# Attention pipeline semaphores given a starting count, with their waits renumbered, and a first-group FFN wait dropped

A Trainium2 kernel in raw Bass, reviewed for correctness before it was run.

## The reference

~~~python
import numpy as np
import jax
import jax.numpy as jnp
def _softmax(x, axis=-1):
    return jax.nn.softmax(x, axis=axis)
def _gelu(x):
    return jax.nn.gelu(x, approximate=True)
def _silu(x):
    return jax.nn.silu(x)
def _sigmoid(x):
    return jax.nn.sigmoid(x)
def _layernorm(x, axis=-1, eps=1e-05):
    m = jnp.mean(x, axis=axis, keepdims=True)
    v = jnp.var(x, axis=axis, keepdims=True)
    return (x - m) / jnp.sqrt(v + eps)
def _scatter_add(tgt, idx, src, axis=0):
    return tgt.at[idx].add(src)
def _segment_sum(src, seg, n):
    return jax.ops.segment_sum(src, seg, n)
kernel_name = 'mk_macaron_d1_jaxref_r8_7cb82f'
def setup_inputs(seed: int=0):
    np.random.seed(seed)
    _w = jnp.asarray
    def _L0_attn_setup():
        import jax, jax.numpy as jnp
        import numpy as np
        DIM = 128
        HEADS = 16
        HIDDEN = 512
        EPS_ATTN = 1e-06
        EPS_LN = 1e-05
        def layer_norm(x, g, b):
            mu = jnp.mean(x, axis=-1, keepdims=True)
            var = jnp.var(x, axis=-1, keepdims=True)
            return (x - mu) * jax.lax.rsqrt(var + EPS_LN) * g + b
        key = jax.random.key(seed)
        ks = jax.random.split(key, 8)
        s = 0.02
        return {'x': jax.random.normal(ks[0], (4, 512, DIM), jnp.float32), 'norm1_g': jnp.ones((DIM,), jnp.float32), 'norm1_b': jnp.zeros((DIM,), jnp.float32), 'qkv_w': jax.random.normal(ks[1], (3 * DIM, DIM), jnp.float32) * s, 'proj_w': jax.random.normal(ks[2], (DIM, DIM), jnp.float32) * s, 'proj_b': jnp.zeros((DIM,), jnp.float32), 'norm2_g': jnp.ones((DIM,), jnp.float32), 'norm2_b': jnp.zeros((DIM,), jnp.float32), 'fc1_w': jax.random.normal(ks[3], (HIDDEN, DIM), jnp.float32) * s, 'fc1_b': jnp.zeros((HIDDEN,), jnp.float32), 'fc2_w': jax.random.normal(ks[4], (DIM, HIDDEN), jnp.float32) * s, 'fc2_b': jnp.zeros((DIM,), jnp.float32)}
    _L0_attn_in = _L0_attn_setup()
    def _L0_ffn_setup():
        import jax, jax.numpy as jnp
        import numpy as np
        DIM = 128
        DEPTH = 6
        HEADS = 16
        DIM_HEAD = 64
        WINDOW = 32
        INNER = HEADS * DIM_HEAD
        DIM_INNER = int(DIM * 4 * 2 / 3)
        QK_SCALE = 8.0
        def shift_tokens(t):
            a, s = jnp.split(t, 2, -1)
            s = jnp.pad(s, ((0, 0), (1, 0), (0, 0)))[:, :-1]
            return jnp.concatenate([a, s], -1)
        def l2norm(t):
            return t / jnp.maximum(jnp.linalg.norm(t, axis=-1, keepdims=True), 1e-12)
        def rotate_half(x):
            x1, x2 = jnp.split(x, 2, -1)
            return jnp.concatenate([-x2, x1], -1)
        def rotary_tables(n):
            half = jnp.arange(0, DIM_HEAD, 2, dtype=jnp.float32)
            inv_freq = 1.0 / 10000.0 ** (half / DIM_HEAD)
            t = jnp.arange(n, dtype=jnp.float32)
            freqs = t[:, None] * inv_freq[None, :]
            freqs = jnp.concatenate([freqs, freqs], -1)
            base_scale = (half + 0.4 * DIM_HEAD) / (1.4 * DIM_HEAD)
            power = (t - n // 2) / (WINDOW // 2)
            scale = base_scale[None, :] ** power[:, None]
            scale = jnp.concatenate([scale, scale], -1)
            return (freqs, scale)
        def local_attention(q, k, v):
            b, h, n, d = q.shape
            w = WINDOW
            nw = n // w
            bq = q.reshape(b, h, nw, w, d)
            bk = k.reshape(b, h, nw, w, d)
            bv = v.reshape(b, h, nw, w, d)
            def look(t):
                p = jnp.pad(t, ((0, 0), (0, 0), (1, 0), (0, 0), (0, 0)))
                return jnp.concatenate([p[:, :, :nw], p[:, :, 1:]], axis=3)
            bk2, bv2 = (look(bk), look(bv))
            seq = jnp.arange(n).reshape(nw, w)
            seq_p = jnp.pad(seq, ((1, 0), (0, 0)), constant_values=-1)
            jt = jnp.concatenate([seq_p[:nw], seq_p[1:]], axis=1)
            it = seq[:, :, None]
            jb = jt[:, None, :]
            mask = (it < jb) | (it > jb + w) | (jb == -1)
            sim = jnp.einsum('bhwie,bhwje->bhwij', bq, bk2) * QK_SCALE
            sim = jnp.where(mask, -jnp.finfo(sim.dtype).max, sim)
            attn = jax.nn.softmax(sim, -1)
            out = jnp.einsum('bhwij,bhwje->bhwie', attn, bv2)
            return out.reshape(b, h, n, d)
        def attn_layer(x, Wqkv, qs, ksc, Wo):
            b, n, _ = x.shape
            qkv = x @ Wqkv
            q, k, v = jnp.split(qkv, 3, -1)
            sh = lambda t: t.reshape(b, n, HEADS, DIM_HEAD).transpose(0, 2, 1, 3)
            q, k, v = (sh(q), sh(k), sh(v))
            q = l2norm(q) * qs
            k = l2norm(k) * ksc
            freqs, scale = rotary_tables(n)
            cos, sin = (jnp.cos(freqs), jnp.sin(freqs))
            q = q * cos * scale + rotate_half(q) * sin * scale
            inv = 1.0 / scale
            k = k * cos * inv + rotate_half(k) * sin * inv
            out = local_attention(q, k, v)
            out = out.transpose(0, 2, 1, 3).reshape(b, n, INNER)
            return out @ Wo
        def ffn_layer(x, g, bln, W1, b1, W2, b2):
            mu = x.mean(-1, keepdims=True)
            var = ((x - mu) ** 2).mean(-1, keepdims=True)
            xn = (x - mu) / jnp.sqrt(var + 1e-05) * g + bln
            hg = xn @ W1 + b1
            a, gate = jnp.split(hg, 2, -1)
            return a * jax.nn.gelu(gate, approximate=False) @ W2 + b2
        key = jax.random.key(seed)
        ks = jax.random.split(key, 8)
        B, N = (2, 256)
        init = lambda k, shape: jax.random.normal(k, shape, jnp.float32) * 0.02
        return {'x': jax.random.normal(ks[0], (B, N, DIM), jnp.float32), 'Wqkv': init(ks[1], (DEPTH, DIM, 3 * INNER)), 'q_scale': jnp.ones((DEPTH, DIM_HEAD), jnp.float32), 'k_scale': jnp.ones((DEPTH, DIM_HEAD), jnp.float32), 'Wo': init(ks[2], (DEPTH, INNER, DIM)), 'ln_g': jnp.ones((DEPTH, DIM), jnp.float32), 'ln_b': jnp.zeros((DEPTH, DIM), jnp.float32), 'W1': init(ks[3], (DEPTH, DIM, 2 * DIM_INNER)), 'b1': jnp.zeros((DEPTH, 2 * DIM_INNER), jnp.float32), 'W2': init(ks[4], (DEPTH, DIM_INNER, DIM)), 'b2': jnp.zeros((DEPTH, DIM), jnp.float32)}
    _L0_ffn_in = _L0_ffn_setup()
    _d = {'L0_attn_x': _L0_attn_in['x'], 'L0_attn_norm1_g': _L0_attn_in['norm1_g'], 'L0_attn_norm1_b': _L0_attn_in['norm1_b'], 'L0_attn_qkv_w': _L0_attn_in['qkv_w'], 'L0_attn_proj_w': _L0_attn_in['proj_w'], 'L0_attn_proj_b': _L0_attn_in['proj_b'], 'L0_attn_norm2_g': _L0_attn_in['norm2_g'], 'L0_attn_norm2_b': _L0_attn_in['norm2_b'], 'L0_attn_fc1_w': _L0_attn_in['fc1_w'], 'L0_attn_fc1_b': _L0_attn_in['fc1_b'], 'L0_attn_fc2_w': _L0_attn_in['fc2_w'], 'L0_attn_fc2_b': _L0_attn_in['fc2_b'], 'L0_ffn_Wqkv': _L0_ffn_in['Wqkv'], 'L0_ffn_q_scale': _L0_ffn_in['q_scale'], 'L0_ffn_k_scale': _L0_ffn_in['k_scale'], 'L0_ffn_Wo': _L0_ffn_in['Wo'], 'L0_ffn_ln_g': _L0_ffn_in['ln_g'], 'L0_ffn_ln_b': _L0_ffn_in['ln_b'], 'L0_ffn_W1': _L0_ffn_in['W1'], 'L0_ffn_b1': _L0_ffn_in['b1'], 'L0_ffn_W2': _L0_ffn_in['W2'], 'L0_ffn_b2': _L0_ffn_in['b2']}
    _x0 = _d['L0_attn_x']
    _d['L0_attn_x'] = jax.random.normal(jax.random.fold_in(jax.random.key(seed), 1), (1, 2048, 128), dtype=_x0.dtype)
    del _x0
    return _d
def reference(L0_attn_x, L0_attn_norm1_g, L0_attn_norm1_b, L0_attn_qkv_w, L0_attn_proj_w, L0_attn_proj_b, L0_attn_norm2_g, L0_attn_norm2_b, L0_attn_fc1_w, L0_attn_fc1_b, L0_attn_fc2_w, L0_attn_fc2_b, L0_ffn_Wqkv, L0_ffn_q_scale, L0_ffn_k_scale, L0_ffn_Wo, L0_ffn_ln_g, L0_ffn_ln_b, L0_ffn_W1, L0_ffn_b1, L0_ffn_W2, L0_ffn_b2):
    def _L0_attn_ref(x, norm1_g, norm1_b, qkv_w, proj_w, proj_b, norm2_g, norm2_b, fc1_w, fc1_b, fc2_w, fc2_b):
        import jax, jax.numpy as jnp
        import numpy as np
        DIM = 128
        HEADS = 16
        HIDDEN = 512
        EPS_ATTN = 1e-06
        EPS_LN = 1e-05
        def layer_norm(x, g, b):
            mu = jnp.mean(x, axis=-1, keepdims=True)
            var = jnp.var(x, axis=-1, keepdims=True)
            return (x - mu) * jax.lax.rsqrt(var + EPS_LN) * g + b
        B, N, C = x.shape
        H = HEADS
        d = C // H
        h = layer_norm(x, norm1_g, norm1_b)
        qkv = jnp.einsum('bnc,oc->bno', h, qkv_w)
        qkv = qkv.reshape(B, N, 3, H, d)
        q = jnp.transpose(qkv[:, :, 0], (0, 2, 1, 3))
        k = jnp.transpose(qkv[:, :, 1], (0, 2, 1, 3))
        v = jnp.transpose(qkv[:, :, 2], (0, 2, 1, 3))
        q = jax.nn.elu(q) + 1.0
        k = jax.nn.elu(k) + 1.0
        kv = jnp.einsum('bhnd,bhne->bhde', k, v)
        ksum = jnp.sum(k, axis=2)
        z = 1.0 / (jnp.einsum('bhnd,bhd->bhn', q, ksum) + EPS_ATTN)
        attn_out = jnp.einsum('bhnd,bhde->bhne', q, kv) * z[..., None]
        attn_out = jnp.transpose(attn_out, (0, 2, 1, 3)).reshape(B, N, C)
        attn_out = jnp.einsum('bnc,oc->bno', attn_out, proj_w) + proj_b
        x = x + attn_out
        h = layer_norm(x, norm2_g, norm2_b)
        h = jax.nn.gelu(jnp.einsum('bnc,hc->bnh', h, fc1_w) + fc1_b, approximate=False)
        h = jnp.einsum('bnh,ch->bnc', h, fc2_w) + fc2_b
        return x + h
    def _L0_ffn_ref(x, Wqkv, q_scale, k_scale, Wo, ln_g, ln_b, W1, b1, W2, b2):
        import jax, jax.numpy as jnp
        import numpy as np
        DIM = 128
        DEPTH = 6
        HEADS = 16
        DIM_HEAD = 64
        WINDOW = 32
        INNER = HEADS * DIM_HEAD
        DIM_INNER = int(DIM * 4 * 2 / 3)
        QK_SCALE = 8.0
        def shift_tokens(t):
            a, s = jnp.split(t, 2, -1)
            s = jnp.pad(s, ((0, 0), (1, 0), (0, 0)))[:, :-1]
            return jnp.concatenate([a, s], -1)
        def l2norm(t):
            return t / jnp.maximum(jnp.linalg.norm(t, axis=-1, keepdims=True), 1e-12)
        def rotate_half(x):
            x1, x2 = jnp.split(x, 2, -1)
            return jnp.concatenate([-x2, x1], -1)
        def rotary_tables(n):
            half = jnp.arange(0, DIM_HEAD, 2, dtype=jnp.float32)
            inv_freq = 1.0 / 10000.0 ** (half / DIM_HEAD)
            t = jnp.arange(n, dtype=jnp.float32)
            freqs = t[:, None] * inv_freq[None, :]
            freqs = jnp.concatenate([freqs, freqs], -1)
            base_scale = (half + 0.4 * DIM_HEAD) / (1.4 * DIM_HEAD)
            power = (t - n // 2) / (WINDOW // 2)
            scale = base_scale[None, :] ** power[:, None]
            scale = jnp.concatenate([scale, scale], -1)
            return (freqs, scale)
        def local_attention(q, k, v):
            b, h, n, d = q.shape
            w = WINDOW
            nw = n // w
            bq = q.reshape(b, h, nw, w, d)
            bk = k.reshape(b, h, nw, w, d)
            bv = v.reshape(b, h, nw, w, d)
            def look(t):
                p = jnp.pad(t, ((0, 0), (0, 0), (1, 0), (0, 0), (0, 0)))
                return jnp.concatenate([p[:, :, :nw], p[:, :, 1:]], axis=3)
            bk2, bv2 = (look(bk), look(bv))
            seq = jnp.arange(n).reshape(nw, w)
            seq_p = jnp.pad(seq, ((1, 0), (0, 0)), constant_values=-1)
            jt = jnp.concatenate([seq_p[:nw], seq_p[1:]], axis=1)
            it = seq[:, :, None]
            jb = jt[:, None, :]
            mask = (it < jb) | (it > jb + w) | (jb == -1)
            sim = jnp.einsum('bhwie,bhwje->bhwij', bq, bk2) * QK_SCALE
            sim = jnp.where(mask, -jnp.finfo(sim.dtype).max, sim)
            attn = jax.nn.softmax(sim, -1)
            out = jnp.einsum('bhwij,bhwje->bhwie', attn, bv2)
            return out.reshape(b, h, n, d)
        def attn_layer(x, Wqkv, qs, ksc, Wo):
            b, n, _ = x.shape
            qkv = x @ Wqkv
            q, k, v = jnp.split(qkv, 3, -1)
            sh = lambda t: t.reshape(b, n, HEADS, DIM_HEAD).transpose(0, 2, 1, 3)
            q, k, v = (sh(q), sh(k), sh(v))
            q = l2norm(q) * qs
            k = l2norm(k) * ksc
            freqs, scale = rotary_tables(n)
            cos, sin = (jnp.cos(freqs), jnp.sin(freqs))
            q = q * cos * scale + rotate_half(q) * sin * scale
            inv = 1.0 / scale
            k = k * cos * inv + rotate_half(k) * sin * inv
            out = local_attention(q, k, v)
            out = out.transpose(0, 2, 1, 3).reshape(b, n, INNER)
            return out @ Wo
        def ffn_layer(x, g, bln, W1, b1, W2, b2):
            mu = x.mean(-1, keepdims=True)
            var = ((x - mu) ** 2).mean(-1, keepdims=True)
            xn = (x - mu) / jnp.sqrt(var + 1e-05) * g + bln
            hg = xn @ W1 + b1
            a, gate = jnp.split(hg, 2, -1)
            return a * jax.nn.gelu(gate, approximate=False) @ W2 + b2
        for i in range(DEPTH):
            x = attn_layer(shift_tokens(x), Wqkv[i], q_scale[i], k_scale[i], Wo[i]) + x
            x = ffn_layer(shift_tokens(x), ln_g[i], ln_b[i], W1[i], b1[i], W2[i], b2[i]) + x
        return x
    x = L0_attn_x
    x = x + 0.5 * _L0_ffn_ref(_layernorm(x, axis=-1), L0_ffn_Wqkv, L0_ffn_q_scale, L0_ffn_k_scale, L0_ffn_Wo, L0_ffn_ln_g, L0_ffn_ln_b, L0_ffn_W1, L0_ffn_b1, L0_ffn_W2, L0_ffn_b2)
    x = x + _L0_attn_ref(_layernorm(x, axis=-1), L0_attn_norm1_g, L0_attn_norm1_b, L0_attn_qkv_w, L0_attn_proj_w, L0_attn_proj_b, L0_attn_norm2_g, L0_attn_norm2_b, L0_attn_fc1_w, L0_attn_fc1_b, L0_attn_fc2_w, L0_attn_fc2_b)
    x = x + 0.5 * _L0_ffn_ref(_layernorm(x, axis=-1), L0_ffn_Wqkv, L0_ffn_q_scale, L0_ffn_k_scale, L0_ffn_Wo, L0_ffn_ln_g, L0_ffn_ln_b, L0_ffn_W1, L0_ffn_b1, L0_ffn_W2, L0_ffn_b2)
    return x
_drawn_inputs = setup_inputs
def setup_inputs(seed=0):
    import zlib
    import numpy as np
    out = dict(_drawn_inputs(seed))
    spreads = {'L0_attn_norm1_g': (1.0, 0.6),
     'L0_attn_norm1_b': (0.0, 0.8),
     'L0_attn_proj_b': (0.0, 0.463),
     'L0_attn_norm2_g': (1.0, 0.6),
     'L0_attn_norm2_b': (0.0, 2.0),
     'L0_attn_fc1_b': (0.0, 0.8),
     'L0_attn_fc2_b': (0.0, 0.488),
     'L0_ffn_q_scale': (1.0, 0.6),
     'L0_ffn_k_scale': (1.0, 0.6),
     'L0_ffn_ln_g': (1.0, 0.6),
     'L0_ffn_ln_b': (0.0, 0.8),
     'L0_ffn_b1': (0.0, 0.8),
     'L0_ffn_b2': (0.0, 0.1)}
    factors = {'L0_attn_qkv_w': 8.0,
     'L0_attn_proj_w': 8.0,
     'L0_ffn_W1': 3.649,
     'L0_ffn_W2': 3.584,
     'L0_attn_fc1_w': 2.785}
    for name, (base, spread) in spreads.items():
        noise = np.random.default_rng([zlib.crc32(name.encode()), seed]).standard_normal(out[name].shape)
        drawn = base * np.exp(spread * noise) if base else spread * noise
        out[name] = jnp.asarray(drawn.astype(out[name].dtype))
    for name, factor in factors.items():
        out[name] = (out[name] * factor).astype(out[name].dtype)
    return out
~~~

## The kernel before

This version passed the check below.

Parts that the change does not touch are left out, as marked.

~~~python
from contextlib import ExitStack
import numpy as np
import concourse.bass as bass
from concourse import mybir
F32 = mybir.dt.float32
BF16 = mybir.dt.bfloat16
I32 = mybir.dt.int32
ALU = mybir.AluOpType
ACT = mybir.ActivationFunctionType
AX = mybir.AxisListType
P = 128
NTOK = 2048
CH = 16
GT = 512
NG = NTOK // GT
DEPTH = 6
HEADS = 16
DH = 64
NP_ = HEADS // 2
WIN = 32
NW = P // WIN
DI = 341
FT = [(0, 114), (114, 114), (228, 113)]
MH = 8
EPS = 1e-5
QK_SCALE = 8.0
MASKED = -1.0e30
RSQRT_MAGIC = float(0x5F3759DF)
RAW, TQ, TK, SB, OB = 0, 2, 3, 4, 6
CEN, VAR, RB, HB, YB = 0, 1, 2, 3, 7
S_G, S_B, S_B2, S_B1A, S_B1G, NSMALL = 0, 1, 2, 3, 6, 9
M_G1, M_B1, M_PB, M_G2, M_B2, M_FC2B, M_FC1B, NMSMALL = 0, 1, 2, 3, 4, 5, 6, 10
def shape_constants():
# ... lines 34 to 41 left out
    rot = np.concatenate(
        [np.concatenate([cos, cos, -sin, sin], 1) * np.tile(s, 4) for s in (scale, 1.0 / scale)], 1)
    rot = rot.astype(np.float32).reshape(CH, P, 4 * DH).transpose(1, 0, 2)
    to_next = np.tile(base ** (P / (WIN // 2)), 4).astype(np.float32).reshape(P, 1)
    q, k = np.arange(P)[:, None] % WIN, np.arange(2 * WIN)[None, :]
# ... lines 47 to 51 left out
    return {
        "c_rot": np.ascontiguousarray(rot.reshape(P, CH * 4 * DH)),
        "c_next": to_next,
        "c_masks": np.ascontiguousarray(masks.reshape(P, 4 * WIN)),
# ... lines 56 to 59 left out
def build(nc, a, out):
    ctx = ExitStack()
    with ctx:
        def sb(name, shape, dt=F32):
            return ctx.enter_context(nc.sbuf_tensor(name, shape, dt))
        def sem(name):
            return ctx.enter_context(nc.semaphore(name))
        XR = sb("XR", [P, NTOK])
        XA = sb("XA", [P, NTOK + 1])
        XB = sb("XB", [P, NTOK + 1])
        ROT = sb("ROT", [P, CH, 4 * DH])
        NEXT = sb("NEXT", [P, 1])
        MASKF = sb("MASKF", [P, 2, 2 * WIN])
        MASK = sb("MASK", [P, 2, 2 * WIN], BF16)
        EYE = sb("EYE", [P, P])
        EYEB = sb("EYEB", [P, P], BF16)
        CENTER = sb("CENTER", [P, P])
        BLOCKS = sb("BLOCKS", [P, P])
        ONES = sb("ONES", [P, P])
        MEAN = sb("MEAN", [P, 1])
        WQKV = sb("WQKV", [P, 3 * HEADS * DH])
        WO = sb("WO", [P, NP_, P])
        QKS = sb("QKS", [P, 4 * DH])
        W1 = sb("W1", [P, 2 * DI])
        W2 = sb("W2", [P, 3, P])
        SMALL = sb("SMALL", [P, NSMALL])
        XS = sb("XS", [P, 2, P])
        RAWQK = sb("RAWQK", [P, 2, HEADS, DH])
        SQ = sb("SQ", [P, 2, HEADS, DH])
        SS = sb("SS", [P, 2 * HEADS])
        NX = sb("NX", [P, 2 * HEADS])
        NU = sb("NU", [P, 2 * HEADS])
        RN = sb("RN", [P, 2, HEADS])
        TAB = sb("TAB", [P, 4 * DH])
        QN = sb("QN", [P, 2, HEADS, DH])
        U = sb("U", [P, 2, HEADS, DH])
        V = sb("V", [P, 2, HEADS, DH])
        QT = sb("QT", [P, 2, NP_, P])
        KT = sb("KT", [P, 2, NP_, WIN + P])
        MX = sb("MX", [P, HEADS])
        SM = sb("SM", [P, 2, HEADS, 2 * WIN])
        SUM = sb("SUM", [P, 2, HEADS])
        PR = sb("PR", [P, HEADS, 2 * WIN])
        PT = sb("PT", [P, NP_, P])
        VS = sb("VS", [P, 2, HEADS * DH])
        V2 = sb("V2", [P, 2, NW, NP_ * DH])
        OT = sb("OT", [P, NP_, P])
        XF = sb("XF", [P, GT])
        D2 = QT[:, 0, 0:4, :].rearrange("p a b -> p (a b)")
        DG = QT[:, 0, 4:8, :].rearrange("p a b -> p (a b)")
        DIAG = QT[:, 1, 0:4, :].rearrange("p a b -> p (a b)")
# ... lines 111 to 114 left out
        XN = sb("XN", [P, 2, GT])
        gb_ = U[:, :, :, :].rearrange("p a b c -> p (a b c)")
        ht_ = V[:, :, :, :].rearrange("p a b c -> p (a b c)")
        GB = gb_.rearrange("p (i t) -> p i t", t=GT)
        HT = ht_.rearrange("p (i t) -> p i t", t=GT)
        XIO = QN[:, :, :, :].rearrange("p a b c -> p (a b c)").rearrange("p (c d) -> p c d", d=P)
        WQ_M = QKS[:, 0:P]
        WQM = sb("WQM", [P, P])
        WKVM = sb("WKVM", [P, 2 * P])
        PROJ = sb("PROJ", [P, P])
        FC1 = sb("FC1", [P, 4 * P])
        FC2 = sb("FC2", [P, 4, P])
        MSMALL = sb("MSMALL", [P, NMSMALL])
        QB = RAWQK[:, :, :, :].rearrange("p a b c -> p (a b c)")
        EL = SQ[:, 0, :, :].rearrange("p a b -> p (a b)")[:, 0:GT]
        K4 = SM[:, 0, :, :].rearrange("p a b -> p (a b)")[:, 0:GT].rearrange("p (j d) -> p j d", d=P)
        VX = sb("VX", [P, 4, P + 1])
        KVM = PR[:, 0:2, :].rearrange("p a b -> p (a b)")
        KSM = PR[:, 2:4, :].rearrange("p a b -> p (a b)")
        KS1 = sb("KS1", [P, 1])
        PS = ctx.enter_context(nc.psum_tensor("PS", [P, 8, 512], F32))
# ... lines 136 to 143 left out
        s_ready = sem("s_ready"); sm_ready = sem("sm_ready"); e_ready = sem("e_ready")
        rs_ready = sem("rs_ready"); p_ready = sem("p_ready")
        pt_ready = sem("pt_ready"); ptev = sem("ptev")
        v2_even = sem("v2_even"); v2_odd = sem("v2_odd")
        o_ready = sem("o_ready"); otev = sem("otev"); wo_ready = sem("wo_ready"); xb_ready = sem("xb_ready")
        xa_ready = sem("xa_ready")
        xf_ready = sem("xf_ready"); cen_ready = sem("cen_ready"); d2_ready = sem("d2_ready")
# ... lines 151 to 161 left out
        def lncount(inv):
            return 4 if inv == 0 else 4 + 4 * DEPTH + 12 + 4
        A_DMAS, F_DMAS, V2_DMAS = 3, 4, 16
        V2_INC = 16 * V2_DMAS
# ... lines 166 to 174 left out
        def layers(eng, attn_step, attn_start, ffn, layer_end=None):
            def stack(inv):
                with eng.Fori(0, DEPTH) as lay:
                    first = eng.snap(lay * CH + inv * DEPTH * CH)
                    def counter(start):
                        kept = {}
# ... lines 181 to 185 left out
                    def v2count(pairs):
                        return eng.snap(lay * (CH // 2 * V2_INC) + (inv * DEPTH * CH // 2 + pairs) * V2_INC)
                    attn_start(inv, lay)
                    for i in (0, 1):
                        attn_step(i, i, counter(first + i), lambda k: v2count(k), True, i >= 1, False, i == 1)
                    with eng.Fori(0, CH // 2 - 1) as j:
                        at = eng.snap(first + j * 2)
                        c = counter(at + 2)
                        v2j = eng.snap(lay * (CH // 2 * V2_INC) + j * V2_INC + (inv * DEPTH * CH // 2) * V2_INC)
                        for p in (0, 1):
                            attn_step(p, eng.snap(j * 2 + (2 + p)), lambda k, p=p: c(k + p),
                                      lambda k: eng.snap(v2j + (k + 1) * V2_INC), True, True, True, False)
                    c = counter(first + CH)
                    v = lambda k: v2count(k + CH // 2)
                    attn_step(0, CH, c, v, False, True, True, False)
                    attn_step(1, CH + 1, lambda k: c(k + 1), v, False, False, True, False)
                    ffn(inv, lay)
            return stack
        @block.tensor
        def _(pe):
# ... lines 206 to 208 left out
            pe.wait_ge(x_in, 16)
            for c in range(CH):
                mm = pe.transpose(PS[:, c // 4, (c % 4) * P:(c % 4 + 1) * P], XIO[:, c, :], EYE[:, :])
                if c % 4 == 3:
# ... lines 213 to 234 left out
            def attn_start(inv, lay):
                pe.wait_ge(attn_w, pe.snap(lay * (16 * A_DMAS) + (inv * DEPTH + 1) * 16 * A_DMAS))
            def project(part, p, done):
                for b in range(2):
                    at = (2 * part + b) * 512
                    mm = pe.matmul(PS[:, RAW + b, :], XS[:, p, :], WQKV[:, at:at + 512], start=True, stop=True)
                mm.then_inc(done, 1)
            def turn(g, p, done):
                for qk in range(2):
                    for j in range(4):
                        pair = 4 * g + j
                        o = PS[:, TQ + qk, j * P:(j + 1) * P]
                        for src in (U, V):
                            mm = pe.matmul(o, src[:, qk, 2 * pair:2 * pair + 2, :].rearrange("p r d -> p (r d)"),
                                           EYE[:, :], is_transpose=True, start=(src is U), stop=(src is V),
                                           skip_group_check=True)
                mm.then_inc(done, 1)
            def step(p, i, c, v2, do_a, do_b, do_c, first):
                q = 1 - p
                if do_a:
                    pe.wait_ge(xs_ready, c(1))
                    if not isinstance(i, int) or i >= 1:
                        pe.wait_ge(v_evac, c(0))
                    project(0, p, raw_q)
                if do_b:
                    pe.wait_ge(u_ready, c(0))
                    pe.wait_ge(vv_ready, c(0))
                    if do_c:
                        pe.wait_ge(xb_ready, c(-2))
                    turn(0, q, t0_ready)
                if do_a:
                    pe.wait_ge(sq_q, c(1))
                    project(1, p, raw_k)
                if do_b:
                    pe.wait_ge(tev0, c(0))
                    turn(1, q, t1_ready)
                if do_a:
                    pe.wait_ge(sq_k, c(1))
                    project(2, p, raw_v)
                if do_b:
                    pe.wait_ge(tev1, c(0))
                    pe.wait_ge(halo_ready, c(0))
                    if do_c:
                        pe.wait_ge(sm_ready, c(-1))
                    for r in range(2):
                        pe.matmul(PS[:, SB + r, :], EYEB[:, :],
                                  rep(MASK[:, 1 if first else 0, :], [P, NP_, 2 * WIN], 1),
                                  start=True, stop=False, skip_group_check=True)
                    for j in range(NP_):
                        for w in range(NW):
                            for r in range(2):
                                mm = pe.matmul(PS[WIN * w:WIN * (w + 1), SB + r, j * 2 * WIN:(j + 1) * 2 * WIN],
                                               QT[DH * r:DH * (r + 1), q, j, WIN * w:WIN * (w + 1)],
                                               KT[DH * r:DH * (r + 1), q, j, WIN * w:WIN * (w + 2)],
                                               start=False, stop=True, skip_group_check=True)
                    mm.then_inc(s_ready, 1)
                if do_c:
                    pe.wait_ge(v2_odd if p else v2_even, v2(0))
                    pe.wait_ge(p_ready, c(-1))
                    if not do_b:
                        pe.wait_ge(xb_ready, c(-2))
                    for j in range(NP_):
                        mm = pe.matmul(PS[:, TQ + j // 4, (j % 4) * P:(j % 4 + 1) * P],
                                       PR[:, 2 * j:2 * j + 2, :].rearrange("p r k -> p (r k)"),
                                       EYE[:, :], is_transpose=True, start=True, stop=True,
                                       skip_group_check=True)
                    mm.then_inc(pt_ready, 1)
                    pe.wait_ge(init, 5)
                    pe.wait_ge(ptev, c(-1))
                    pe.wait_ge(otev, c(-2))
                    for j in range(NP_):
                        for w in range(NW):
                            for r in range(2):
                                half = DH * (j % 2)
                                at = (j // 2) * P + WIN * w
                                mm = pe.matmul(PS[half:half + DH, OB + r, at:at + WIN],
                                               V2[DH * r:DH * (r + 1), p, w, j * DH:(j + 1) * DH],
                                               PT[DH * r:DH * (r + 1), j, WIN * w:WIN * (w + 1)],
                                               start=True, stop=True, skip_group_check=True)
                    mm.then_inc(o_ready, 1)
                    pe.wait_ge(otev, c(-1))
                    for h in range(NP_):
                        mm = pe.matmul(PS[:, TQ, 0:P], WO[:, h, :], OT[:, h, :], start=(h == 0), stop=(h == NP_ - 1))
                    mm.then_inc(wo_ready, 1)
            def ffn(inv, lay):
                L = pe.snap(lay * 4 + (lncount(inv) + 0))
                G = pe.snap(lay * 4 + inv * DEPTH * 4)
                G3 = pe.snap(lay * 12 + inv * DEPTH * 12)
                pe.wait_ge(ffn_w, pe.snap(lay * (16 * F_DMAS) + (inv * DEPTH + 1) * 16 * F_DMAS))
                def xf(g):
                    return pe.snap(G + g + 1)
                ln_center(pe.snap(L + 0), XF[:, :], xf_ready, xf(0))
                ln_var(pe.snap(L + 0))
                ln_spread(pe.snap(L + 0))
                for g in range(NG):
                    more = g + 1 < NG
                    v = pe.snap(L + (g + 1))
                    if more:
                        ln_center(v, XF[:, :], xf_ready, xf(g + 1))
                    pe.wait_ge(ln_done, v)
                    for t in range(6):
                        gate, n = t < 3, t % 3
                        if t == 3 and more:
                            ln_var(v)
                        if g == 0 and t < 3:
                            pass
                        elif t in (1, 2):
                            pe.wait_ge(ht_ready, pe.snap(G3 + (3 * g - 3 + t)))
                        elif t == 0:
                            pe.wait_ge(gelu_ready, pe.snap(G3 + 3 * g))
                        elif t == 3:
                            pe.wait_ge(ht_ready, pe.snap(G3 + 3 * g))
                        else:
                            pe.wait_ge(gelu_ready, pe.snap(G3 + (3 * g + t - 3)))
                        at, rows = FT[n]
                        at += DI if gate else 0
                        pe.matmul(PS[0:rows, HB + (6 * g + t) % 4, :], W1[:, at:at + rows], XN[:, g % 2, :],
                                  start=True, stop=True).then_inc(h_ready, 1)
                    if more:
                        ln_spread(v)
                    pe.wait_ge(ht_ready, pe.snap(G3 + (3 * g + 3)))
                    if g > 0:
                        pe.wait_ge(xa_ready, pe.snap(G + (g + 4 + 4 * inv)))
                    for n, (_, rows) in enumerate(FT):
                        mm = pe.matmul(PS[:, YB, :], W2[0:rows, n, :], HT[0:rows, n, :], start=(n == 0), stop=(n == 2))
                    mm.then_inc(y_ready, 1)
            stack = layers(pe, step, attn_start, ffn)
# ... lines 362 to 371 left out
            pe.wait_ge(mid_w, 16 * 6)
            v0 = 4 + 4 * DEPTH
            for g in range(NG):
                ln(v0 + 2 * g, XR[:, g * GT:(g + 1) * GT], xr_half, NG)
# ... lines 376 to 389 left out
                for j in range(4):
                    mm = pe.matmul(PS[:, 7, 0:P + 1], K4[:, j, :], VX[:, j, :], start=(g == 0 and j == 0),
                                   stop=(g == NG - 1 and j == 3))
                mm.then_inc(kv_ready, 1)
            pe.wait_ge(kvm_ready, 1)
# ... lines 395 to 418 left out
            pe.wait_ge(xr_half, 2 * NG)
            for c in range(CH):
                mm = pe.transpose(PS[:, c // 4, (c % 4) * P:(c % 4 + 1) * P], XR[:, c * P:(c + 1) * P], EYE[:, :])
                if c % 4 == 3:
                    mm.then_inc(o_t, 1)
        @block.scalar
        def _(act):
# ... lines 426 to 437 left out
            def attn_start(inv, lay):
                act.wait_ge(init, 5)
                act.wait_ge(xa_ready, act.snap(lay * 4 + (inv * DEPTH * 4 + 4 + 4 * inv)))
            def step(p, i, c, v2, do_a, do_b, do_c, first):
                q = 1 - p
# ... lines 443 to 457 left out
                    act.activation(KT[:, q, 4 * g:4 * g + 4, WIN:], PS[:, TK, :].rearrange("p (j t) -> p j t", t=P),
                                   ACT.Copy).then_inc(done, 1)
                if do_b:
                    evac(0, t0_ready, tev0)
                if do_a:
                    act.wait_ge(raw_k, c(1))
                    act.activation(RAWQK[:, 1].rearrange("p (b h) d -> p b (h d)", b=2), src, ACT.Copy)
                    act.activation(SQ[:, 1].rearrange("p (b h) d -> p b (h d)", b=2), src, ACT.Square).then_inc(sq_k, 1)
                if do_b:
                    evac(1, t1_ready, tev1)
                    act.wait_ge(tev1, c(0))
                    act.activation(KT[:, p, :, 0:WIN], KT[:, q, :, P:P + WIN], ACT.Copy,
                                   scale=NEXT[:, :]).then_inc(halo_ready, 1)
                if do_a:
                    act.wait_ge(raw_v, c(1))
                    if not isinstance(i, int):
                        act.wait_ge(v2_odd if p else v2_even, v2(0))
                        act.wait_ge(v2_even if p else v2_odd, v2(p))
                    elif i == 1:
                        act.wait_ge(v2_even, v2(1))
                    act.activation(VS[:, p, :].rearrange("p (b t) -> p b t", b=2), src, ACT.Copy).then_inc(v_evac, 1)
                if do_c:
                    act.wait_ge(pt_ready, c(-1))
                    act.activation(PT[:, :, :].rearrange("p (b j) t -> p b (j t)", b=2), PS[:, TQ:TQ + 2, :],
                                   ACT.Copy).then_inc(ptev, 1)
                if do_b:
                    act.wait_ge(sm_ready, c(0))
                    act.activation(SM[:, q], SM[:, q], ACT.Exp, scale=QK_SCALE).then_inc(e_ready, 1)
                if do_c:
                    act.wait_ge(o_ready, c(1))
                    act.activation(OT[:, :, :].rearrange("p (b j) t -> p b (j t)", b=2), PS[:, OB:OB + 2, :],
                                   ACT.Copy).then_inc(otev, 1)
            def ffn(inv, lay):
                L = act.snap(lay * 4 + lncount(inv))
                G3 = act.snap(lay * 12 + inv * DEPTH * 12)
                H6 = act.snap(lay * 24 + inv * DEPTH * 24)
                act.wait_ge(ffn_w, act.snap(lay * (16 * F_DMAS) + (inv * DEPTH + 1) * 16 * F_DMAS))
                def shifted(g):
                    if g > 0:
                        act.wait_ge(cen_ready, act.snap(L + g))
                    at = g * GT
                    act.activation(XF[0:DH, :], XB[0:DH, at + 1:at + 1 + GT], ACT.Copy)
                    act.activation(XF[DH:P, :], XB[DH:P, at:at + GT], ACT.Copy).then_inc(xf_ready, 1)
                act.wait_ge(xb_ready, act.snap(lay * CH + (inv * DEPTH + 1) * CH))
                shifted(0)
                ln(L, SMALL[:, S_G:S_G + 1])
                for g in range(NG):
                    if g + 1 < NG:
                        shifted(g + 1)
                        ln(act.snap(L + (g + 1)), SMALL[:, S_G:S_G + 1])
                    for n, (_, rows) in enumerate(FT):
                        act.wait_ge(h_ready, act.snap(H6 + (6 * g + n + 1)))
                        if g > 0:
                            act.wait_ge(ht_ready, act.snap(G3 + (3 * g - 2 + n)))
                        act.activation(GB[0:rows, n, :], PS[0:rows, HB + (6 * g + n) % 4, :], ACT.Gelu,
                                       bias=SMALL[0:rows, S_B1G + n:S_B1G + n + 1]).then_inc(gelu_ready, 1)
            stack = layers(act, step, attn_start, ffn)
            for g in range(NG):
                ln(g, 1.0, prev=g > 0)
            stack(0)
            act.wait_ge(mid_w, 16 * 6)
            v0 = 4 + 4 * DEPTH
            for g in range(NG):
                ln(v0 + 2 * g, 1.0)
                ln(v0 + 2 * g + 1, MSMALL[:, M_G1:M_G1 + 1])
                act.wait_ge(el_q, g + 1)
# ... lines 524 to 534 left out
                if g > 0:
                    act.wait_ge(my_ready, g)
                for n in range(4):
                    ins = act.activation(HT[:, n, :], PS[:, 3 + n, :], ACT.Gelu,
                                         bias=MSMALL[:, M_FC1B + n:M_FC1B + n + 1])
                ins.then_inc(mg_ready, 1)
            for g in range(NG):
                ln(lncount(1) - 4 + g, 1.0)
            stack(1)
            for b in range(4):
                act.wait_ge(o_t, b + 1)
                act.activation(XIO[:, 4 * b:4 * b + 4, :], PS[:, b, :].rearrange("p (c d) -> p c d", d=P),
                               ACT.Copy).then_inc(o_c, 1)
        @block.vector
        def _(dve):
            dve.memset(ONES[:, :], 1.0).then_inc(init, 1)
            dve.memset(MEAN[:, :], 1.0 / P).then_inc(init, 1)
            dve.memset(XA[:, 0:1], 0.0).then_inc(init, 1)
            dve.memset(XB[:, 0:1], 0.0).then_inc(init, 1)
            dve.memset(VX[:, :, P:P + 1], 1.0).then_inc(init, 1)
            dve.memset(VS[:, 1, :], 0.0).then_inc(o_ready, 2)
            dve.memset(KT[:, 0, :, 0:WIN], 0.0).then_inc(halo_ready, 1)
            def rsqrt(y, x, half, u, eps, eps_op):
                dve.tensor_scalar(x, x, eps, None, eps_op)
                dve.drain()
                dve.tensor_scalar(half, x, -0.5, None, ALU.mult)
                dve.tensor_scalar(u.bitcast(I32), x.bitcast(I32), 1, None, ALU.logical_shift_right)
                dve.drain()
                dve.tensor_scalar(y.bitcast(I32), u.bitcast(I32), -1.0, RSQRT_MAGIC, ALU.mult, ALU.add)
                for n in range(3):
                    dve.drain()
                    dve.tensor_tensor(u, y, half, ALU.mult)
                    dve.drain()
                    dve.tensor_tensor(u, u, y, ALU.mult)
                    dve.drain()
                    last = dve.scalar_tensor_tensor(y, u, 1.5, y, ALU.add, ALU.mult)
                return last
            def value(v, k):
                return v + k if isinstance(v, int) else dve.snap(v + k)
            def ln_rstd(v):
                dve.wait_ge(var_ready, value(v, 1))
                dve.tensor_copy(V4[:, :], PS[:, VAR, 0:4])
                dve.drain()
                rsqrt(R4[:, :], V4[:, :], NX4[:, :], NU4[:, :], EPS, ALU.add).then_inc(r4_ready, 1)
                dve.drain()
# ... lines 580 to 591 left out
                    ins = dve.tensor_scalar(o, o, bias, None, ALU.add)
                ins.then_inc(ln_done, 1)
                if done is not None:
                    dve.engine_nop().then_inc(done, 1)
            def attn_start(inv, lay):
                pass
            def step(p, i, c, v2, do_a, do_b, do_c, first):
                q = 1 - p
                if do_a:
                    dve.wait_ge(sq_q, c(1))
                    dve.tensor_reduce(SS[:, 0:HEADS], SQ[:, 0], AX.X, ALU.add)
                    dve.wait_ge(sq_k, c(1))
                    dve.tensor_reduce(SS[:, HEADS:2 * HEADS], SQ[:, 1], AX.X, ALU.add)
                    dve.drain()
                    rsqrt(RN[:, :, :].rearrange("p a b -> p (a b)"), SS[:, :], NX[:, :], NU[:, :], 1e-24, ALU.max)
                    dve.drain()
                if do_b:
                    dve.wait_ge(s_ready, c(0))
                    sc = PS[:, SB:SB + 2, :].rearrange("p b (j k) -> p (b j) k", k=2 * WIN)
                    dve.tensor_reduce(MX[:, :], sc, AX.X, ALU.max)
                    dve.drain()
                    if not isinstance(i, int):
                        dve.wait_ge(p_ready, c(-2))
                    dve.tensor_tensor(SM[:, q], sc, rep(MX[:, :], [P, HEADS, 2 * WIN], 2),
                                      ALU.subtract).then_inc(sm_ready, 1)
                if do_a:
                    if not isinstance(i, int) or i >= 1:
                        dve.wait_ge(vv_ready, c(0))
                    for k in range(2):
                        ins = dve.tensor_tensor(QN[:, k], RAWQK[:, k], rep(RN[:, k, :], [P, HEADS, DH], 2), ALU.mult)
                    ins.then_inc(qn_ready, 1)
                    dve.drain()
                    dve.wait_ge(tab_ready, c(1))
                    if not isinstance(i, int) or i >= 1:
                        dve.wait_ge(t1_ready, c(0))
                    for k in range(2):
                        ins = dve.tensor_tensor(paired(U[:, k]), split(QN[:, k]),
                                                per_dim(TAB[:, 2 * k * DH:(2 * k + 1) * DH], DH), ALU.mult)
                    ins.then_inc(u_ready, 1)
                if do_b:
                    dve.wait_ge(e_ready, c(0))
                    dve.tensor_reduce(SUM[:, q, :], SM[:, q], AX.X, ALU.add)
                    dve.drain()
                    dve.reciprocal(SUM[:, q, :], SUM[:, q, :]).then_inc(rs_ready, 1)
                if do_c:
                    dve.wait_ge(wo_ready, c(-1))
                    at = (i - 2) * P + 1
                    dve.tensor_tensor(XB[:, bass.ds(at, P)], PS[:, TQ, 0:P], XA[:, bass.ds(at, P)],
                                      ALU.add).then_inc(xb_ready, 1)
            def ffn(inv, lay):
                L = dve.snap(lay * 4 + lncount(inv))
                G = dve.snap(lay * 4 + inv * DEPTH * 4)
                G3 = dve.snap(lay * 12 + inv * DEPTH * 12)
                H6 = dve.snap(lay * 24 + inv * DEPTH * 24)
                dve.wait_ge(ffn_w, dve.snap(lay * (16 * F_DMAS) + (inv * DEPTH + 1) * 16 * F_DMAS))
                ln_rstd(L)
                ln_diag(L)
# ... lines 649 to 684 left out
            dve.wait_ge(mid_w, 16 * 6)
            v0 = 4 + 4 * DEPTH
            for g in range(NG):
                s = slice(1 + g * GT, 1 + (g + 1) * GT)
# ... lines 689 to 732 left out
                dve.scalar_tensor_tensor(XB[:, s], PS[:, 7, :], MSMALL[:, M_FC2B:M_FC2B + 1], XB[:, s], ALU.add, ALU.add)
                dve.drain()
                r = XR[:, g * GT:(g + 1) * GT]
                dve.tensor_tensor(r, r, XB[:, s], ALU.add).then_inc(xr_mid, 1)
            norm_in(lncount(1) - 4, 1)
            stack(1)
            dve.drain()
            add_half()
        @block.gpsimd
        def _(pool):
            pool.wait_ge(consts, 16 * 6)
            def attn_start(inv, lay):
                pool.wait_ge(attn_w, pool.snap(lay * (16 * A_DMAS) + (inv * DEPTH + 1) * 16 * A_DMAS))
            def step(p, i, c, v2, do_a, do_b, do_c, first):
                if do_a:
                    if not isinstance(i, int) or i >= 1:
                        pool.wait_ge(u_ready, c(0))
                        pool.wait_ge(vv_ready, c(0))
                    rot = ROT[:, bass.ds(i, 1), :].rearrange("p a b -> p (a b)")
                    pool.tensor_tensor(TAB[:, :], rot, QKS[:, :], ALU.mult).then_inc(tab_ready, 1)
                if do_c:
                    pool.wait_ge(rs_ready, c(-1))
                    pool.wait_ge(pt_ready, c(-2))
                    pool.tensor_tensor(paired(PR[:, :, :]), split(SM[:, p]),
                                       split(SUM[:, p, :].unsqueeze(2)).broadcast_to([P, 2, NP_, 2 * WIN]),
                                       ALU.mult).then_inc(p_ready, 1)
                if do_a:
                    pool.wait_ge(tab_ready, c(1))
                    pool.wait_ge(qn_ready, c(1))
                    if not isinstance(i, int) or i >= 1:
                        pool.wait_ge(t1_ready, c(0))
                    half = DH // 2
                    for k in range(2):
                        for h in range(2):
                            t = TAB[:, (2 * k + 1) * DH + h * half:(2 * k + 1) * DH + (h + 1) * half]
                            ins = pool.tensor_tensor(paired(V[:, k])[:, :, :, h * half:(h + 1) * half],
                                                     split(QN[:, k])[:, :, :, (1 - h) * half:(2 - h) * half],
                                                     per_dim(t, half), ALU.mult)
                    ins.then_inc(vv_ready, 1)
            def ffn(inv, lay):
                pass
            stack = layers(pool, step, attn_start, ffn)
            stack(0)
            stack(1)
        @block.sync
        def _(sp):
            for t, n in ((EYE, "c_eye"), (CENTER, "c_center"), (BLOCKS, "c_blocks"), (NEXT, "c_next")):
                sp.dma_start(t[:, :], a[n]).then_inc(consts, 16)
            sp.dma_start(MASKF[:, :, :].rearrange("p a b -> p (a b)"), a["c_masks"]).then_inc(consts, 16)
            sp.dma_start(XIO, a["x"].rearrange("b (c p) d -> p (b c) d", p=P)).then_inc(x_in, 16)
            sp.dma_start(ROT[:, :, :].rearrange("p a b -> p (a b)"), a["c_rot"]).then_inc(consts, 16)
            def load_attn(lay):
                sp.dma_start(WQKV[:, :], a["wqkv"][bass.ds(lay, 1)].rearrange("l p n -> p (l n)")).then_inc(attn_w, 16)
                sp.dma_start(WO[:, :, :], a["wo"][bass.ds(lay, 1)].rearrange("l (h p) n -> p (l h) n", p=P)).then_inc(attn_w, 16)
                sp.dma_start(QKS[:, :], a["qks"][bass.ds(lay, 1), :].broadcast_to([P, 4 * DH])).then_inc(attn_w, 16)
            def load_ffn(lay):
                sp.dma_start(W1[:, :], a["w1"][bass.ds(lay, 1)].rearrange("l p n -> p (l n)")).then_inc(ffn_w, 16)
                sp.dma_start(W2[0:FT[0][1], 0:2, :],
                             a["w2"][bass.ds(lay, 1), 0:FT[2][0]].rearrange("l (i p) n -> p (l i) n", i=2)).then_inc(ffn_w, 16)
                sp.dma_start(W2[0:FT[2][1], 2, :],
                             a["w2"][bass.ds(lay, 1), FT[2][0]:DI].rearrange("l p n -> p (l n)")).then_inc(ffn_w, 16)
                sp.dma_start(SMALL[:, :], a["small"][bass.ds(lay, 1)].rearrange("l p n -> p (l n)")).then_inc(ffn_w, 16)
            load_attn(0)
            for t, n in ((WQM, "m_q"), (WKVM, "m_kv"), (PROJ, "m_proj"), (FC1, "m_fc1"), (MSMALL, "m_small")):
                sp.dma_start(t[:, :], a[n]).then_inc(mid_w, 16)
            sp.dma_start(FC2[:, :, :], a["m_fc2"].rearrange("(n p) d -> p n d", p=P)).then_inc(mid_w, 16)
            def attn_start(inv, lay):
                sp.wait_ge(init, 5)
                if inv == 0:
                    sp.wait_ge(xa_ready, sp.snap(lay * 4 + 4))
                else:
                    sp.wait_ge(xa_ready, sp.snap(lay * 4 + (DEPTH * 4 + 8)))
                load_ffn(lay)
            def step(p, i, c, v2, do_a, do_b, do_c, first):
                if not do_a:
                    return
                done = v2_odd if p else v2_even
                sp.wait_ge(v_evac, c(1))
                sp.wait_ge(o_ready, c(1))
                for r in range(2):
                    cols = slice(r * 512, (r + 1) * 512)
                    for w in range(NW):
                        own = VS[WIN * w:WIN * (w + 1), p, cols]
                        before = VS[WIN * (w - 1):WIN * w, p, cols] if w else VS[P - WIN:P, 1 - p, cols]
                        sp.dma_start(V2[DH * r:DH * r + WIN, p, w, :], before).then_inc(done, 16)
                        sp.dma_start(V2[DH * r + WIN:DH * (r + 1), p, w, :], own).then_inc(done, 16)
            def ffn(inv, lay):
                sp.wait_ge(init, 5)
                sp.wait_ge(xb_ready, sp.snap(lay * CH + (inv * DEPTH + 1) * CH))
                load_attn(lay + 1)
            sp.wait_ge(init, 5)
            sp.wait_ge(halo_ready, 1)
            stack = layers(sp, step, attn_start, ffn)
            stack(0)
            stack(1)
            sp.wait_ge(attn_w, 16 * A_DMAS * (2 * DEPTH + 1))
            for b in range(4):
                sp.wait_ge(o_c, b + 1)
                sp.dma_start(out.rearrange("b (c p) d -> p (b c) d", p=P)[:, 4 * b:4 * b + 4, :],
                             XIO[:, 4 * b:4 * b + 4, :]).then_inc(stored, 16)
            sp.wait_ge(stored, 16 * 4)
def kernel(**inputs):
    import concourse.bacc as bacc
    from concourse.bass_utils import run_bass_kernel_spmd
    def get(name):
        return np.ascontiguousarray(inputs[name])
    def again(w):
        return np.concatenate([w, w[:1]], 0)
    def swapped(w):
        return np.concatenate([w[:, DH // 2:], w[:, :DH // 2]], 1)
    def tiles(v):
# ... lines 844 to 865 left out
    aps = {n: nc.dram_tensor(n, v.shape, mybir.dt.from_np(v.dtype), kind="ExternalInput").ap() for n, v in arrays.items()}
    out = nc.dram_tensor("out", (1, NTOK, P), F32, kind="ExternalOutput").ap()
# ... lines 868 to 871 left out
~~~

## The change

Four semaphores of the attention pipeline (`p_ready`, `pt_ready`, `otev`, `xb_ready`) now start at one, raised by `engine_nop` instructions on the vector engine during setup. Every wait on them moves up by one, so the steady loop uses `c(-1)`, `c(0)` and `c(1)` and no longer needs a separate snapped value for `c(-2)`. The FFN also skips the tensor engine's `ht_ready` wait for the first value tile of group 0, because the previous layer already waited for that count.

~~~diff
--- before.py
+++ after.py
@@ -259,9 +259,9 @@
                 if do_b:
                     pe.wait_ge(u_ready, c(0))
                     pe.wait_ge(vv_ready, c(0))
                     if do_c:
-                        pe.wait_ge(xb_ready, c(-2))
+                        pe.wait_ge(xb_ready, c(-1))
                     turn(0, q, t0_ready)
                 if do_a:
                     pe.wait_ge(sq_q, c(1))
                     project(1, p, raw_k)
@@ -289,20 +289,20 @@
                                                start=False, stop=True, skip_group_check=True)
                     mm.then_inc(s_ready, 1)
                 if do_c:
                     pe.wait_ge(v2_odd if p else v2_even, v2(0))
-                    pe.wait_ge(p_ready, c(-1))
+                    pe.wait_ge(p_ready, c(0))
                     if not do_b:
-                        pe.wait_ge(xb_ready, c(-2))
+                        pe.wait_ge(xb_ready, c(-1))
                     for j in range(NP_):
                         mm = pe.matmul(PS[:, TQ + j // 4, (j % 4) * P:(j % 4 + 1) * P],
                                        PR[:, 2 * j:2 * j + 2, :].rearrange("p r k -> p (r k)"),
                                        EYE[:, :], is_transpose=True, start=True, stop=True,
                                        skip_group_check=True)
                     mm.then_inc(pt_ready, 1)
                     pe.wait_ge(init, 5)
                     pe.wait_ge(ptev, c(-1))
-                    pe.wait_ge(otev, c(-2))
+                    pe.wait_ge(otev, c(-1))
                     for j in range(NP_):
                         for w in range(NW):
                             for r in range(2):
                                 half = DH * (j % 2)
@@ -311,9 +311,9 @@
                                                V2[DH * r:DH * (r + 1), p, w, j * DH:(j + 1) * DH],
                                                PT[DH * r:DH * (r + 1), j, WIN * w:WIN * (w + 1)],
                                                start=True, stop=True, skip_group_check=True)
                     mm.then_inc(o_ready, 1)
-                    pe.wait_ge(otev, c(-1))
+                    pe.wait_ge(otev, c(0))
                     for h in range(NP_):
                         mm = pe.matmul(PS[:, TQ, 0:P], WO[:, h, :], OT[:, h, :], start=(h == 0), stop=(h == NP_ - 1))
                     mm.then_inc(wo_ready, 1)
             def ffn(inv, lay):
@@ -335,9 +335,9 @@
                     for t in range(6):
                         gate, n = t < 3, t % 3
                         if t == 3 and more:
                             ln_var(v)
-                        if g == 0 and t < 3:
+                        if g == 0 and t < 4:
                             pass
                         elif t in (1, 2):
                             pe.wait_ge(ht_ready, pe.snap(G3 + (3 * g - 3 + t)))
                         elif t == 0:
@@ -476,9 +476,9 @@
                     elif i == 1:
                         act.wait_ge(v2_even, v2(1))
                     act.activation(VS[:, p, :].rearrange("p (b t) -> p b t", b=2), src, ACT.Copy).then_inc(v_evac, 1)
                 if do_c:
-                    act.wait_ge(pt_ready, c(-1))
+                    act.wait_ge(pt_ready, c(0))
                     act.activation(PT[:, :, :].rearrange("p (b j) t -> p b (j t)", b=2), PS[:, TQ:TQ + 2, :],
                                    ACT.Copy).then_inc(ptev, 1)
                 if do_b:
                     act.wait_ge(sm_ready, c(0))
@@ -497,9 +497,9 @@
                         act.wait_ge(cen_ready, act.snap(L + g))
                     at = g * GT
                     act.activation(XF[0:DH, :], XB[0:DH, at + 1:at + 1 + GT], ACT.Copy)
                     act.activation(XF[DH:P, :], XB[DH:P, at:at + GT], ACT.Copy).then_inc(xf_ready, 1)
-                act.wait_ge(xb_ready, act.snap(lay * CH + (inv * DEPTH + 1) * CH))
+                act.wait_ge(xb_ready, act.snap(lay * CH + ((inv * DEPTH + 1) * CH + 1)))
                 shifted(0)
                 ln(L, SMALL[:, S_G:S_G + 1])
                 for g in range(NG):
                     if g + 1 < NG:
@@ -553,8 +553,10 @@
             dve.memset(XB[:, 0:1], 0.0).then_inc(init, 1)
             dve.memset(VX[:, :, P:P + 1], 1.0).then_inc(init, 1)
             dve.memset(VS[:, 1, :], 0.0).then_inc(o_ready, 2)
             dve.memset(KT[:, 0, :, 0:WIN], 0.0).then_inc(halo_ready, 1)
+            for started in (p_ready, pt_ready, otev, xb_ready):
+                dve.engine_nop().then_inc(started, 1)
             def rsqrt(y, x, half, u, eps, eps_op):
                 dve.tensor_scalar(x, x, eps, None, eps_op)
                 dve.drain()
                 dve.tensor_scalar(half, x, -0.5, None, ALU.mult)
@@ -610,9 +612,9 @@
                     sc = PS[:, SB:SB + 2, :].rearrange("p b (j k) -> p (b j) k", k=2 * WIN)
                     dve.tensor_reduce(MX[:, :], sc, AX.X, ALU.max)
                     dve.drain()
                     if not isinstance(i, int):
-                        dve.wait_ge(p_ready, c(-2))
+                        dve.wait_ge(p_ready, c(-1))
                     dve.tensor_tensor(SM[:, q], sc, rep(MX[:, :], [P, HEADS, 2 * WIN], 2),
                                       ALU.subtract).then_inc(sm_ready, 1)
                 if do_a:
                     if not isinstance(i, int) or i >= 1:
@@ -751,9 +753,9 @@
                     rot = ROT[:, bass.ds(i, 1), :].rearrange("p a b -> p (a b)")
                     pool.tensor_tensor(TAB[:, :], rot, QKS[:, :], ALU.mult).then_inc(tab_ready, 1)
                 if do_c:
                     pool.wait_ge(rs_ready, c(-1))
-                    pool.wait_ge(pt_ready, c(-2))
+                    pool.wait_ge(pt_ready, c(-1))
                     pool.tensor_tensor(paired(PR[:, :, :]), split(SM[:, p]),
                                        split(SUM[:, p, :].unsqueeze(2)).broadcast_to([P, 2, NP_, 2 * WIN]),
                                        ALU.mult).then_inc(p_ready, 1)
                 if do_a:
@@ -817,9 +819,9 @@
                         sp.dma_start(V2[DH * r:DH * r + WIN, p, w, :], before).then_inc(done, 16)
                         sp.dma_start(V2[DH * r + WIN:DH * (r + 1), p, w, :], own).then_inc(done, 16)
             def ffn(inv, lay):
                 sp.wait_ge(init, 5)
-                sp.wait_ge(xb_ready, sp.snap(lay * CH + (inv * DEPTH + 1) * CH))
+                sp.wait_ge(xb_ready, sp.snap(lay * CH + ((inv * DEPTH + 1) * CH + 1)))
                 load_attn(lay + 1)
             sp.wait_ge(init, 5)
             sp.wait_ge(halo_ready, 1)
             stack = layers(sp, step, attn_start, ffn)
~~~

## The check

The check is the build for the chip, then a run in the instruction-level simulator with its race detector on. The run must end, and the outputs must be finite and agree with the reference within bounds. The ways it can end:

A. it passes
B. a data race: two accesses to the same memory (SBUF, PSUM or DRAM) that nothing orders, a PSUM bank conflict among them
C. a semaphore race: a wait that different increments can meet, or an increment or clear that is not ordered with a wait and can change what the wait sees
D. deadlock or hang: instructions wait on each other for ever, whether the build finds the cycle, the simulator stops, or the run times out
E. NaN or inf turns up in an output or on the way
F. wrong values: finite, but they differ from the reference by more than the check allows
G. a read of memory that was never written or still holds another tile's data, or an access out of bounds
H. the build refuses the kernel: no space, an operand or instruction that the hardware rules do not allow, or a check of the builder such as low-precision accumulation
I. the chip stops the program with an error

## The review, before the run

**Shifted waits, enumerated.** Each of the four semaphores gains exactly one increment, so each wait must rise by exactly one.
- `p_ready`: PE goes from `c(-1)` to `c(0)`, DVE from `c(-2)` to `c(-1)`.
- `pt_ready`: ACT goes from `c(-1)` to `c(0)`, Pool from `c(-2)` to `c(-1)`.
- `otev`: PE goes from `c(-2)`/`c(-1)` to `c(-1)`/`c(0)`.
- `xb_ready`: both PE waits go to `c(-1)`. The ACT and SP FFN waits become `(inv * DEPTH + 1) * CH + 1`.

`ptev`, `wo_ready`, `o_ready` and `rs_ready` get no new increment and keep their numbers. No visible wait is missed.

**Counts.** In the loop, `c(k)` equals first+i+k. Steps 2 to 17 run `do_c`, which gives 16 increments per layer.
- Layer 0, i=2: Pool waits `pt_ready`≥1 and the nop supplies it. PE waits `p_ready`≥2, which is the nop plus Pool. ACT waits `pt_ready`≥2. PE waits `otev`≥1, then ≥2.
- Layer 1, i=2: PE waits `xb_ready`≥17, and layer 0 left 1+16=17.
- FFN of layer 0: `xb_ready`≥17 needs all sixteen chunks.
- Drain step 17 uses `lambda k: c(k + 1)`, so `c(-1)` is first+16. That is the nop plus the chunks through step 16, which PE needs before it rewrites bank TQ.

**Semaphores raised by two engines.** Three of them now have a DVE increment besides their usual producer, so the first waits must have only one possible satisfier.
- `pt_ready`: PE's first increment needs `p_ready`≥2, which needs Pool, which first waits `pt_ready`≥1. Only the nop can meet that.
- `otev`: ACT's first increment needs `o_ready`≥3, so it follows PE's output matmul, which follows PE's `otev`≥1.
- `p_ready`: Pool's first increment follows `rs_ready`≥1. DVE raises that in step 1, after the nops in its in-order queue.
- `xb_ready`: DVE is the only incrementer.

Later increments stay chained. PE's next `pt_ready` follows `ptev`, and Pool's next `p_ready` follows `pt_ready`. At i=2, DVE's `p_ready`≥1 may run before or after Pool's first increment, but the nop alone meets it. The passing version already mixes producers this way: DVE memsets raise `o_ready` and `halo_ready`, which PE and ACT raise later.

**Deadlock.** The nops stand before `norm_in` and every stack and wait on nothing. `engine_nop().then_inc` is already used in this kernel.

**Dropped FFN wait.** At g=0, t=3 the wait was `ht_ready`≥G3. The previous layer's g=3 made PE wait for G3_prev+12, which equals G3. For inv=1, lay=0 the value is 72, already waited for in layer 5 of inv=0. For the first layer it was 0. The tile uses bank 3+3=6. Its other recent reader is ACT's OT evacuation, and PE's `otev` wait in step 17 covers it. The wait was redundant.

**Buffers reused.**
- PR: Pool overwrites it after PE's transposes, through `pt_ready`.
- PT: this path is unchanged.
- OB banks: rewritten after `otev` for the previous chunk.
- SM: DVE's overwrite is also covered by its previous `wo_ready` wait.
- TQ: rewritten only after `xb_ready` confirms that DVE read the projection. The skill's PSUM page requires cross-engine ordering per bank and quadrant, and these waits provide the same edges as before.

**Shapes, dtypes, numerics.** No operand or arithmetic changes. The lazy counters simply snap fewer values.

**Least trust.** The omitted lines, chiefly ACT's step prologue and DVE's FFN, could hold an unshifted wait on one of these semaphores. Such a wait would be one chunk too weak. The visible producers and consumers already form complete handshakes, so none seems needed there.

Chances: A 90%, B 3%, C 3%, D 1%, E 0.5%, F 1%, G 0.5%, H 0.8%, I 0.2%.
Forecast: A.

## The result

The version passed the check.

## Which parts matter

Each of these was run through the same check:

- the change without its part at lines 293 to 304 (from `pe.wait_ge(p_ready, c(-1))`) of the kernel before: failed with a data race ("RaceCondition: Single-core race (core 0) / READ(PR) without proper synchronization with prior op WRITE(PR) which is Pool instruction #17, but this READ is only synchronized with Pool instructions through #15. / Prior Instruction I-5281 :  PL TensorTensor wait:S[pt_ready]>=R[Pool_tmp_5277] out=[dt.float32@PR_set:[[1024, 128], [64, 2], [128, 8], [1, 64]]] in=[dt.float32@SM_set:[[2048, 128], [1, 1024]], dt.float32@SUM_set:[[32, 128], [1, 16], [0, 64]]] op=AluOpType.mult  update:S[p_ready]++1")
- the change without its part at lines 480 to 501 (from `act.wait_ge(pt_ready, c(-1))`) of the kernel before: failed with a data race ("PsumBankConflict: PSUM bank conflict (core 0): PE WRITE(PS) and the earlier Activation READ(PS) both use PSUM bank 2, partitions 0-31, and nothing orders them: the earlier instruction is Activation instruction #47 and engine PE is only synchronized with Activation instructions through #44. Two engines may not access one 2048-byte PSUM bank within the same 32-partition quadrant at the same time, reads included and whether or not their bytes overlap (here partitions 0-127 on Activation and 0-127 on PE): the bank is one single-ported RAM per partition and t")
- the change without its part at lines 755 to 821 (from `pool.wait_ge(pt_ready, c(-2))`) of the kernel before: failed with a data race ("RaceCondition: Single-core race (core 0) / READ(WO) without proper synchronization with prior op WRITE(WO) that updates attn_w to 80, but this READ only waited on attn_w >= 48. The prior op is SDMA packets on HWDGE queue of SP (qSPDynamicHW) engines 0,1,2,3,4,5,6,7,8,9,10,11,12,13,14,15 (#277 on engine 0). / Prior Instruction I-5595 :  SP DMACopy out=[dt.float32@WO_set:[[1024, 128], [128, 8], [1, 128]], R64[SP_bcreg0_lo:SP_bcreg0_hi]] in=[dt.float32@wo_set:R[SP_tmp_5593][[128, 128], [16384, 8], [1, 128]], R64[SP_bcreg0_lo:SP_bcreg0_hi]] queue=qSPDynamicH")

## Why

The change adds one increment to each of four semaphores, in `for started in (p_ready, pt_ready, otev, xb_ready):`, and must raise every wait on them by exactly one. It passes because the two sides agree. Three runs with a part left out show what a mismatch does.

**`p_ready`.** At step i, with `first` increments carried in, the nop and the earlier steps give first+i-1. Pool's multiply at this step makes first+i. PE's `pe.wait_ge(p_ready, c(0))` therefore still covers the multiply that writes PR. With the part at lines 293 to 304 left out, PE kept `c(-1)`, which the count before this step already meets. The run failed with "READ(PR) without proper synchronization with prior op WRITE(PR)", and the named write is the Pool instruction that raises `p_ready`.

**`pt_ready` on ACT.** `act.wait_ge(pt_ready, c(0))` holds the PT copy until PE has transposed into banks TQ and TQ+1, which are 2 and 3. With `c(-1)` at i=2 of the first layer the wait is 1. The nop meets it, so nothing holds the copy behind PE's transposes. The run without lines 480 to 501 failed with a bank conflict between a PE write and an Activation read in bank 2. That fits the early copy. The part also holds ACT's FFN wait on `xb_ready`, so the report does not isolate one line, though the bank points to the copy.

**`xb_ready` on SP.** After 16 chunks the count is first+17, and the new wait is `(inv * DEPTH + 1) * CH + 1` plus `lay * CH`. With the old number, the nop and fifteen chunks suffice. `load_attn(lay + 1)` may then overwrite WO before the last projection has read it.

The run without lines 755 to 821 failed on this. The read waited on `attn_w` for 48, and the write raises `attn_w` to 80. The first load gives 3 × 16 = 48. The next layer's WQKV gives 64 and its WO gives 80. Pool's `pt_ready` wait also kept its old number in the same run, and the report says nothing about it.

**Two engines raising one semaphore.** Pool's first `p_ready` increment follows `rs_ready`, which DVE raises after the nops. PE's first `pt_ready` increment needs `p_ready` at 2, and Pool can supply that only after it has waited for `pt_ready` at 1. ACT's first `otev` increment needs `o_ready` at 3, which PE raises after its own `otev` wait at 1. So the nop comes first in each case. Only DVE raises `xb_ready`.

**The start.** Without the nops, Pool's `pool.wait_ge(pt_ready, c(-1))` would stand ahead of its first `p_ready` increment, while PE waits for `p_ready` ahead of its first `pt_ready` increment. Neither could move. This is not run.

**The dropped FFN wait.** At g=0, t=3 it asked for `ht_ready` at G3. PE has already waited for the previous layer's `G3 + (3 * g + 3)` at g=3, which is the same number: 12 per layer, and 72 at the start of the second stack. In the very first layer it was 0. The last attention reader of bank 6 is ACT's OT copy, which `pe.wait_ge(otev, c(0))` covers.

**Not settled.** No run leaves out PE's first `xb_ready` hunk, the `otev` wait at `c(0)`, DVE's `p_ready` wait or the `t < 4` condition alone. For these the count and the overall pass are the evidence. The run without lines 293 to 304 also kept the old numbers of PE's second `xb_ready` wait and its first `otev` wait, and its report speaks to neither.

## On a chip

No chip run is shown, so the pass leaves open whether the same orderings hold in real timing. The Trainium skill's page "PSUM — Partial Sum Buffer" says that a PSUM bank collision on the chip raises an error while the run still finishes, so the TQ and OB handshakes matter there too. By the code, the new nops only supply starting counts and stand in for no data, so they need not signal that any earlier work has completed.

## The review in hindsight

The forecast was right, and the deciding step was counting each semaphore's increments against its waits: "Each of the four semaphores gains exactly one increment, so each wait must rise by exactly one." The runs with a part left out bear this out for PE's `p_ready`, for ACT's part with `pt_ready`, and for SP's `xb_ready`. The check "FFN of layer 0: `xb_ready`≥17 needs all sixteen chunks" is the number whose old value let WO be reloaded too early.

The question of two engines raising one semaphore was also closed by naming the dependency that puts the nop first, not by trusting that setup runs early.

One small gap is that the FFN's `xb_ready` waits were treated only as counts. The review did not say that SP's wait guards WO against the next layer's load, which is where an unshifted wait fails. The doubt about lines left out was fair, and the pass shows no fault there.

## What to carry to other kernels

When a semaphore gets an extra starting increment, list every wait on it on every engine, including those at phase ends and those that guard weight loads, and raise each by the same amount. A wait left at its old number is met one step early. In the runs above it did not hang but showed as a data race on a buffer, a PSUM bank or a weight tile. Where the extra increment comes from a second engine, show what forces it before the usual producer's first one.
